# A change to a kernel

A Trainium2 kernel in raw Bass. Each change is traced through the code before it is run; then its result is given, and at the end why.

## The inputs

From the reference program:

~~~python
kernel_name = 'mk_gps_d1_gnn_r8_1ba78e'
~~~

The reference program's inputs, by name, type and shape:

~~~text
x: float32 [1250, 1024]
src: int32 [20000]
dst: int32 [20000]
L0_gnn_W_self0: float32 [1024, 1024]
L0_gnn_W_neigh0: float32 [1024, 1024]
L0_gnn_b0: float32 [1024]
L0_gnn_W_self1: float32 [1024, 1024]
L0_gnn_W_neigh1: float32 [1024, 1024]
L0_gnn_b1: float32 [1024]
L0_mix_Wq: float32 [1024, 1024]
L0_mix_bq: float32 [1024]
L0_mix_Wk: float32 [1024, 1024]
L0_mix_bk: float32 [1024]
L0_mix_Wv: float32 [1024, 1024]
L0_mix_bv: float32 [1024]
L0_mix_Wo: float32 [1024, 1024]
L0_mix_bo: float32 [1024]
L0_ffn_w_gate: float32 [384, 1024]
L0_ffn_w_up: float32 [384, 1024]
L0_ffn_w_down: float32 [1024, 384]
~~~

## The kernel

This version passes the check below. Parts that the changes do not touch are left out, as marked.

~~~python
from contextlib import ExitStack
import concourse.bass as bass
from concourse import mybir
F32 = mybir.dt.float32
F16 = mybir.dt.float16
I32 = mybir.dt.int32
ALU = mybir.AluOpType
ACT = mybir.ActivationFunctionType
AX = mybir.AxisListType
ABSMAX = bass.bass_isa.ReduceOp.max
P = 128
MAGIC = 1.5 * 2.0 ** 23
XSCALE = 1024.0
S_H, MAX_S, S_FW, Q_X, Q_U, Q_G, Q_GS, Q_O, S_DN, TMP, TMP2, DFAC, INV_O, INV_S = (
    0, 1, 2, 4, 6, 8, 10, 12, 14, 16, 18, 20, 21, 22)
WO_, WN0, WN1, WS1 = range(4)
X2, MG, MGS, MU, MO = range(5)
class Steps:
    def __init__(self, eng, sem):
        self.eng, self.sem, self.k = eng, sem, 0
    def __call__(self, ins):
        self.k += 1
        ins.then_inc(self.sem, 1)
        self.eng.wait_ge(self.sem, self.k)
def build(nc, x, src, dst, Ws0, Wn0, b0, Ws1, Wn1, b1, Wq, bq, Wk, bk, Wv, bv, Wo, bo, wgate, wup, wdown, out):
    N, D = x.shape
    E = src.shape[0]
    I = wup.shape[0]
    KC = D // P
    NT = 10
    TP = N // NT
    NP = N + 6
    ET, EP = 160, E // 160
    EH = ET // 2
    NPC = 8
    CPP = ET // NPC
    CELLS = P * 12240
    NZ = 6
    IC = I // P
    BLK = 32
    NBLK = D // BLK
    NF = 3 * IC
    HD = D // 2
    NR = 4
    NCOLS = [(a, min(a + 512, N)) for a in range(0, N, 512)]
    FCOLS = [(a, a + 2 * TP) for a in range(0, N, 2 * TP)]
    NR_F = len(FCOLS)
    UG = [(m, r) for m in (1, 0) for r in range(NR_F)]
    OCOLS = [(0, TP), (TP, 4 * TP), (4 * TP, N)]
    assert E % ET == 0 and D % P == 0 and I % P == 0 and N % NT == 0 and EP == TP and (N + 3) * N <= CELLS
    ctx = ExitStack()
    with ctx:
        top = [16512]
        def region(nbytes):
            at = top[0]
            top[0] += -(-nbytes // 32) * 32
            assert top[0] <= 229312, top[0]
            return at
        def size(shape, dt):
            n = 4 if dt in (F32, I32) else 2
            for s in shape[1:]:
                n *= s
            return n
        def sb(name, shape, dt, offset=None):
            if offset is None:
                offset = region(size(shape, dt))
            return nc.alloc_sbuf_tensor_at(name, shape, dt, offset=offset)
        class Area:
            def __init__(self, at, end):
                self.at, self.end = at, end
            def __call__(self, name, shape, dt):
                t = nc.alloc_sbuf_tensor_at(name, shape, dt, offset=self.at)
                self.at += -(-size(shape, dt) // 64) * 64
                assert self.at <= self.end, (name, self.at - self.end)
                return t
        RA = region(40192)
        RB = region(40960)
        RC = region(40960)
        RD = region(NT * NP * 2)
        RF = region(NR * 4096)
        RE = region(2 * 16384)
        RG = region(10240)
        RZ = top[0]
        xnT = sb("xnT", [P, KC, 2, NP], F16, RA)
        hT = sb("hT", [P, KC, 2, NP], F16, RA)
        x2nT = sb("x2nT", [P, KC, N], F32, RA)
# ... lines 87 to 89 left out
        VT = sb("VT", [P, KC, 2, NP], F16, RB)
        P16 = sb("P16", [P, NT, 2, D], F16, RB)
        codeT = sb("codeT", [P, KC, 2, N], F16, RB)
        whl = sb("whl", [P, 4, 2, KC, P], F16, RC)
        T = sb("T", [P, 2, N], F32, RC + 16384)
# ... lines 95 to 97 left out
        AT = sb("AT", [P, NT, NP], F16, RD)
        raw = sb("raw", [P, NR, D], F32, RF)
        xs2 = sb("xs2", [P, 2, D], F32, RF)
        U = sb("U", [P, IC * N], F32, RD)
        G = sb("G", [P, IC * N], F32, RD + 15008)
# ... lines 103 to 131 left out
        bias = const("bias", [P, 4, KC], F32)
# ... lines 133 to 149 left out
        sv = const("sv", [P, 24], F32)
        kv = const("kv", [P, 4], F32)
        omax = const("omax", [P, 3, NR_F * IC], F32)
        neg_magic = const("neg_magic", [P, 1], F32)
        pos_magic = const("pos_magic", [P, 1], F32)
# ... lines 155 to 162 left out
        s_ug = const("s_ug", [P, NF], F32)
# ... lines 164 to 169 left out
        ps = ctx.enter_context(nc.psum_tensor("ps", [P, 4096], F32))
        ps16 = ps[:, :].bitcast(F16)
        def bank(b, n=1):
            return ps[:, b * 512:(b + n) * 512]
        def acc(par):
            return ps[:, par * 1536:par * 1536 + 1536]
        s_scr = nc.dram_tensor("s_scratch", (D, N), F32, kind="Internal").ap()
        diag_scr = nc.dram_tensor("diag_scratch", (P * (P + 1),), F32, kind="Internal").ap()
        key_scr = nc.dram_tensor("key_scratch", (E,), F32, kind="Internal").ap()
        at_scr = [nc.dram_tensor(f"at_scratch{b}", (CELLS, 1), F32, kind="Internal").ap() for b in range(2)]
        w_scr = nc.dram_tensor("w_scratch", (NF, P, 2 * D), F16, kind="Internal").ap()
        def sem(name):
            return ctx.enter_context(nc.semaphore(name))
# ... lines 183 to 197 left out
        dve_step, act_step, pool_step = sem("dve_step"), sem("act_step"), sem("pool_step")
# ... lines 199 to 219 left out
        fw_max, fw_all, fw_s, fw_hi, fwt_done, fwt_free = (
            sem(n) for n in ("fw_max", "fw_all", "fw_s", "fw_hi", "fwt_done", "fwt_free"))
        ag1_done, ag1_half, ag1_free = sem("ag1_done"), sem("ag1_half"), sem("ag1_free")
        v2_ok, std2_ok, ln2_ok, xs2_ok, xt2_done, xt2_free = (
            sem(n) for n in ("v2_ok", "std2_ok", "ln2_ok", "xs2_ok", "xt2_done", "xt2_free"))
        qx_ok, s_ug_ok, c_lin, c_hi, c_lo = (sem(n) for n in ("qx_ok", "s_ug_ok", "c_lin", "c_hi", "c_lo"))
        ug_done, ug_free = sem("ug_done"), [sem("ug_free0"), sem("ug_free1")]
        g_step, g_round, gs_step, gs_round, u_step, u_round, o_step, o_round = (
            sem(n) for n in ("g_step", "g_round", "gs_step", "gs_round", "u_step", "u_round", "o_step", "o_round"))
        gate_ok, sig_ok, o_code, o_hi, o_lo = (sem(n) for n in ("gate_ok", "sig_ok", "o_code", "o_hi", "o_lo"))
        dn_done, dn_free = sem("dn_done"), sem("dn_free")
        def acc_of(c):
            return acc(c % 2)
        def turned_to(t):
            return bank(6 if t % 2 == 0 else 4, 2)
        NORMED = ((0, 2), (2, 5), (5, 8), (8, NT))
        TOGETHER = [(0, 0, 2), (0, 2, 6)] + [(g, 0, 4) for g in range(1, KC)]
        def sums_of(n):
            g, a, b = TOGETHER[n]
            at_n = bank(3) if n == 0 else bank(7)[:, 8 * (n % 2):8 * (n % 2) + 8]
            return at_n[:, a:b]
        def w_sums_of(w):
            return bank(7)[:, 32 + KC * w:32 + KC * (w + 1)]
        XW = (Wq, Wk, Wv, Ws0)
        MW = {WN0: Wn0, WO_: Wo, WN1: Wn1, WS1: Ws1}
        BQ, BK, BV, B0 = range(4)
        ring, at = [], {}
        def enter(*entry):
            at[entry] = len(ring)
            ring.append(entry)
        for i in range(4):
# ... lines 251 to 261 left out
        def behind(n, t, *entry):
            enter(*entry)
            jobs.setdefault((n, t), []).append(entry)
# ... lines 265 to 287 left out
        def landed(eng, r):
            eng.wait_ge(raw_in[r % NR], 16 * (r // NR + 1))
        def worked(eng, r):
            eng.wait_ge(raw_free[r % NR], r // NR + 1)
        def ffn_chunk(j):
            if j < IC:
                return wdown.rearrange("(t p) i -> p t i", p=P)[:, :, j * P:(j + 1) * P]
            m, b = divmod(j - IC, IC)
            return (wup, wgate)[m][b * P:(b + 1) * P, :].rearrange("p (k n) -> p k n", n=P)
        DEG_TILE = 34
        W_SUMS = {9: WN0, 29: WN1, 40: WS1}
        HALVES = ((WO_, 0), (WO_, 1), (WN0, 0), (WN0, 1), (WN1, 0), (WN1, 1), (WS1, 0), (WS1, 1))
        def half_bank(i):
            return bank((i + 5) % 6)
        def ag1_banks(t, h, n=1):
            return bank(2 * ((t + 1) % 3) + h, n)
        PART_TILE = {14 + 2 * s: s for s in range(NT)}
        def part_of(s):
            return (1, s) if s < 6 else (0, s - 6)
        def half_index(w, part):
            return HALVES.index((w, part))
        def w9(j, *of):
            return w_last[:, of[0], of[1]] if j == NF - 1 else w8[:, j, of[0], of[1]]
        SPLIT = TP // 16 * 16
        def load_rows(sp, tile, of, t, done):
            if t + 1 < NT:
                sp.dma_start(tile[:, t, :], of[t * TP:t * TP + P, :]).then_inc(done, 32)
            else:
                sp.dma_start(tile[:SPLIT, t, :], of[t * TP:t * TP + SPLIT, :]).then_inc(done, 16)
                sp.dma_start(tile[SPLIT:TP, t, :], of[t * TP + SPLIT:(t + 1) * TP, :]).then_inc(done, 16)
        def chunks(buf):
            return buf[:, :].rearrange("p (c n) -> p c n", c=IC)
        def cols(c):
            return slice(c * N, (c + 1) * N)
        def rows(t):
            return slice(t * TP, (t + 1) * TP)
        block = ctx.enter_context(nc.Block())
        @block.sync
        def _(sp):
# ... lines 327 to 356 left out
            with nc.allow_non_contiguous_dma(reason="biases, a feature on each partition"):
                for n, b in enumerate((bq, bk, bv, b0)):
                    sp.dma_start(bias[:, n, :], b.rearrange("(k p) -> p k", p=P)).then_inc(bias_in, 16)
            ahead = [NR]
            def load_ahead(n):
                for _ in range(n):
                    if ahead[0] < len(ring):
                        load(ahead[0])
                        ahead[0] += 1
            def load_keys(p):
                if p >= 2:
                    sp.wait_ge(key_used, p - 1)
                sp.dma_start(key_b[:, p % 2, :],
                             key_scr[p * CPP * EP:(p + 1) * CPP * EP].partition_broadcast(P)).then_inc(key_in[p % 2], 16)
# ... lines 371 to 376 left out
            def store_s(g):
                sp.wait_ge(xn_free[1], 2 * g + 2)
                sp.dma_start(s_scr[g * P:(g + 1) * P, :], (S_a, S_b)[g % 2][:, :]).then_inc(s_out[g % 2], 16)
# ... lines 380 to 395 left out
            def after_tile(n, t):
                load_ahead(len(jobs.get((n, t), ())))
            def reload_s(g):
                if g == 0:
                    sp.wait_ge(mm_free, 20)
                elif g == 1:
                    sp.wait_ge(mm_done, 40)
                else:
                    sp.wait_ge(t_ok, g - 1)
                sp.dma_start((S_b, S_c)[g % 2][:, :], s_scr[g * P:(g + 1) * P, :]).then_inc(s_in[g % 2], 16)
# ... lines 406 to 434 left out
        def _(pool):
# ... lines 436 to 448 left out
            pool.iota(spare_c[:, :], pattern=[[1, 1]], base=N * N, channel_multiplier=1,
                      allow_small_or_imprecise_dtypes=True).then_inc(pads_set, 1)
            pool.memset(zeros[:, :], 0.0).then_inc(zeros_set, 1)
            def whole(e):
                pool.wait_ge(all_max, e + 1)
                pool.partition_all_reduce(ag[:, e:e + 1], am[:, e:e + 1], P, ABSMAX).then_inc(all_done, 1)
            def ffn_max(j):
                pool.wait_ge(fw_max, j + 1)
                pool.partition_all_reduce(ag_fw[:, j:j + 1], am_fw[:, j:j + 1], P, ABSMAX).then_inc(fw_all, 1)
# ... lines 458 to 475 left out
            def load_parts(s):
                q, k = part_of(s)
                if s == 0:
                    for b in range(2):
                        pool.wait_ge(scattered[b], 16 * (ET // 2))
                elif s == 6:
                    pool.wait_ge(b1_ok, NT)
                else:
                    pool.wait_ge(at_ok, s)
                for b in range(2):
                    pool.dma_start(parts[q][:, b, 0:N],
                                 at_scr[b][s * TP * N:(s * TP + P) * N, :].rearrange("(p n) o -> p (n o)", n=N)
                                 ).then_inc(parts_in[q], 16)
            load_parts(0)
            pool.wait_ge(b1_in, 16)
            for t in range(NT):
                pool.wait_ge(mm_free, NT + t + 1)
                pool.tensor_tensor(x_acc[:TP, t, :], x_acc[:TP, t, :], b1_b[:TP, :], ALU.add).then_inc(b1_ok, 1)
                if t in (4, 6, 8):
                    load_parts(t // 2 - 1)
            for s in range(4, NT):
                load_parts(s)
            for j in range(NF):
                ffn_max(j)
            for e in (X2, MG, MGS, MU, MO):
                whole(e)
        @block.scalar
        def _(act):
            steps = Steps(act, act_step)
            act.wait_ge(diag_set, 1)
            act.dma_start(diag_scr.rearrange("(p c) -> p c", p=P), diagonal[:, :]).then_inc(diag_out, 16)
            act.wait_ge(diag_out, 16)
            act.dma_start(ident32[:, :], diag_scr[0:P * P].rearrange("(p c) -> p c", p=P)).then_inc(ident_in, 16)
            def deviations(n):
                a, b = NORMED[n]
                act.wait_ge(var_ok, b)
                act.activation(ln[:TP, 1, a:b], ln[:TP, 0, a:b], ACT.Sqrt).then_inc(std_ok, 1)
            def xn_tile(t):
                act.wait_ge(ln_ok, 1 + [a <= t < b for a, b in NORMED].index(True))
                if t >= 2:
                    act.wait_ge(xt_done, t - 1)
                act.activation(xs[:TP, t % 2, :], x_all[:TP, t, :], ACT.Identity, bias=ln[:TP, 3, t:t + 1],
                               scale=ln[:TP, 0, t:t + 1]).then_inc(xs_ok, 1)
            def turned_hi(t):
                act.wait_ge(xt_done, t + 1)
                if t == 0:
                    act.wait_ge(pads_set, 2)
                act.activation(xnT[:, :, 0, rows(t)], turned_to(t).rearrange("p (k n) -> p k n", n=P)[:, :, 0:TP],
                               ACT.Copy).then_inc(xt_hi, 1)
# ... lines 525 to 541 left out
            def chunk_hi(g, i):
                c = 4 * g + i
                act.wait_ge(scale_ok, g + 2 if g > 0 else 1 + i // 2)
                if g > 0:
                    act.wait_ge(xn_done, c - 3)
                act.activation(whl[:, i, 0, :, :].rearrange("p k n -> p (k n)"), raw[:, at["chunk", g, i] % NR, :], ACT.Copy,
                               scale=sc[:, g % 2, i:i + 1]).then_inc(w_hi, 1)
            def half_hi(w, part, j):
                r = at["half", w, part, j]
# ... lines 551 to 566 left out
            def ffn_hi(j):
                r = at["ffn", j]
                act.wait_ge(fw_s, j + 1)
                if j > 0:
                    act.wait_ge(fwt_done, j)
                act.activation(fw16[:, 0, :, :].rearrange("p k n -> p (k n)"), raw[:, r % NR, :], ACT.Copy,
                               scale=sv[:, S_FW:S_FW + 1]).then_inc(fw_hi, 1)
            def job(entry):
                kind, *of = entry
# ... lines 576 to 586 left out
            def v_high(g):
                act.wait_ge(v_ready, g + 1)
                act.activation(VT[:, g, 0, 0:N], Qs[:, :], ACT.Copy).then_inc(v_hi, 1)
            def s_out_tile(g):
                act.wait_ge(xn_done, 4 * g + 4)
                if g >= 2:
                    act.wait_ge(s_out[g % 2], 16 * (g // 2))
                act.activation((S_a, S_b)[g % 2][:, :], acc_of(4 * g + 3)[:, 0:N], ACT.Identity,
                               bias=bias[:, B0, g:g + 1],
                               scale=inv[:, g % 2, 3:4]).then_inc(xn_free[1], 1)
            deviations(0)
            xn_tile(0)
# ... lines 599 to 627 left out
            for g in range(KC):
# ... lines 629 to 632 left out
                act.activation(Qs[:, :], acc_of(4 * g)[:, 0:N], ACT.Identity,
                               bias=bias[:, BQ, g:g + 1], scale=inv[:, par, 0:1]).then_inc(xn_free[0], 1)
                if g + 1 < KC:
                    norms(g + 2, range(4))
# ... lines 637 to 642 left out
                act.activation(T[:, 0, :], acc_of(4 * g + 1)[:, 0:N], ACT.Identity,
                               bias=bias[:, BK, g:g + 1], scale=inv[:, par, 1:2]).then_inc(xn_free[1], 1)
                act.wait_ge(k_min, g + 1)
                act.activation(T[:, 1, :], T[:, 1, :], ACT.Exp).then_inc(k_exp, 1)
# ... lines 647 to 659 left out
            def behind_tile(i):
                for entry in jobs.get(divmod(i, NT), ()):
                    job(entry)
            for i in range(20):
# ... lines 664 to 666 left out
                behind_tile(i)
            def p_high(i, scale):
                h, t = divmod(i % 20, NT)
                act.wait_ge(mm_done, i + 1)
                act.activation(P16[:TP, t, 0, h * HD:(h + 1) * HD], half_bank(i)[:TP, :], ACT.Copy,
                               scale=scale).then_inc(p_hi, 1)
            for i in range(20, 40):
                p_high(i, 2.0 ** -15)
# ... lines 675 to 684 left out
            def second_norm(t):
                act.wait_ge(ln2_ok, t + 1)
                if t >= 2:
                    act.wait_ge(xt2_done, t - 1)
                act.activation(xs2[:TP, t % 2, :], x_acc[:TP, t, :], ACT.Identity, bias=ln[:TP, 3, t:t + 1],
                               scale=ln[:TP, 2, t:t + 1]).then_inc(xs2_ok, 1)
            def turned_x2(t):
                act.wait_ge(xt2_done, t + 1)
                act.activation(x2nT[:, :, rows(t)],
                               bank(6, 2).rearrange("p (k n) -> p k n", n=P)[:, :, 0:TP],
                               ACT.Copy).then_inc(xt2_free, 1)
            def code_high(r):
                a, b = FCOLS[r]
                act.wait_ge(c_lin, r + 1)
                act.activation(codeT[:, :, 0, a:b], x2nT[:, :, a:b], ACT.Identity,
                               bias=neg_magic[:, :]).then_inc(c_hi, 1)
            for t in range(NT):
                act.wait_ge(v2_ok, t + 1)
                act.activation(ln[:TP, 1, t:t + 1], ln[:TP, 0, t:t + 1], ACT.Sqrt).then_inc(std2_ok, 1)
                second_norm(t)
                if t + 1 < NT:
                    turned_x2(t)
            code_high(0)
            turned_x2(NT - 1)
            for r in range(1, NR_F):
                code_high(r)
            def ug_out(n):
                m, r = UG[n]
                lo, hi = FCOLS[r]
                act.wait_ge(ug_done, n + 1)
                for b in range(IC):
                    last = act.activation((U, G)[m][:, b * N + lo:b * N + hi],
                                          acc(n % 2)[:, b * 512:b * 512 + hi - lo],
                                          ACT.Copy, scale=s_ug[:, IC + IC * m + b:IC + IC * m + b + 1])
                last.then_inc(ug_free[n % 2], 1)
            act.wait_ge(s_ug_ok, 1)
            for n in range(NR_F):
                ug_out(n)
            def round_code(buf, s, sem_out):
                act.activation(buf, buf, ACT.Identity, bias=pos_magic[:, :], scale=sv[:, s + 1:s + 2]).then_inc(sem_out, 1)
            act.wait_ge(g_step, 1)
            for c in range(1, IC):
                round_code(G[:, cols(c)], Q_G, g_round)
            for c in range(IC):
                act.wait_ge(gate_ok, c + 1)
                steps(act.activation(Sg[:, cols(c)], G[:, cols(c)], ACT.Sigmoid))
                act.activation(Sg[:, cols(c)], Sg[:, cols(c)], ACT.Identity, bias=pos_magic[:, :],
                               scale=65536.0).then_inc(sig_ok, 1)
                ug_out(NR_F + c)
            act.wait_ge(gs_step, 1)
            for c in range(1, IC):
                round_code(G[:, cols(c)], Q_GS, gs_round)
            ug_out(2 * NR_F - 2)
            ug_out(2 * NR_F - 1)
            act.wait_ge(u_step, 1)
            for c in range(1, IC):
                round_code(U[:, cols(c)], Q_U, u_round)
            act.wait_ge(o_step, 1)
            for r, (a, b) in enumerate(OCOLS):
                if r == 0:
                    act.wait_ge(o_code, 1)
                else:
                    act.activation(chunks(G)[:, :, a:b], chunks(G)[:, :, a:b], ACT.Identity, bias=pos_magic[:, :],
                                   scale=sv[:, Q_O + 1:Q_O + 2]).then_inc(o_round, 1)
                    act.wait_ge(o_round, r)
                act.activation(o16[:, :, 0, a:b], chunks(G)[:, :, a:b], ACT.Identity,
                               bias=neg_magic[:, :]).then_inc(o_hi, 1)
        @block.tensor
        def _(pe):
            pe.wait_ge(ident_in, 16)
            def turn_xn(t):
                pe.wait_ge(xs_ok, t + 1)
                if t >= 2:
                    pe.wait_ge(xt_free, t - 1)
                for k in range(KC):
                    mm = pe.transpose(turned_to(t)[:, k * P:k * P + TP], xs[:TP, t % 2, k * P:(k + 1) * P],
                                      ident32[:TP, :TP])
                mm.then_inc(xt_done, 1)
            def sums(n):
                g, a, b = TOGETHER[n]
                pe.wait_ge(squares_ok, n + 1)
                if n == 0:
                    pe.wait_ge(pads_set, 1)
                elif n >= 3:
                    pe.wait_ge(scale_ok, n - 1)
                pe.matmul(sums_of(n), ones32[:, :], nq[:, g % 2, a:b], start=True, stop=True).then_inc(sums_ok, 1)
            def w_sums(w):
                worked(pe, at["norm", w, KC - 1])
                pe.matmul(w_sums_of(w), ones32[:, :], mw[:, w, :], start=True, stop=True).then_inc(w_sums_ok, 1)
            def columns(c, n, k0=0, k1=KC):
                i = c % 4
                a, b = NCOLS[n]
                for k in range(k0, k1):
                    for wp, ap in ((0, 0), (0, 1), (1, 0)):
                        mm = pe.matmul(acc_of(c)[:, a:b], whl[:, i, wp, k, :], xnT[:, k, ap, a:b],
                                       start=(k == 0 and wp == 0 and ap == 0), stop=(k == KC - 1 and wp == 1))
                return mm
            def product(c):
                i = c % 4
                worked(pe, at["chunk", c // 4, i])
                if c >= 2:
                    pe.wait_ge(xn_free[c % 2], c // 2)
                for k in range(KC):
                    for wp, ap in ((0, 0), (0, 1), (1, 0)):
                        for a, b in NCOLS:
                            mm = pe.matmul(acc_of(c)[:, a:b], whl[:, i, wp, k, :], xnT[:, k, ap, a:b],
                                           start=(k == 0 and wp == 0 and ap == 0), stop=(k == KC - 1 and wp == 1))
                mm.then_inc(xn_done, 1)
            def degrees(a, b):
                for s in range(NT):
                    for c in range(a, b, 512):
                        d = min(c + 512, b)
                        mm = pe.matmul(bank(6, 2)[:, c - a:d - a], ones16[:TP, :], AT[:TP, s, c:d],
                                       start=(s == 0), stop=(s == NT - 1))
                mm.then_inc(deg_done, 1)
# ... lines 800 to 834 left out
            def turn_ffn(j):
                r = at["ffn", j]
                worked(pe, r)
                if j == 0:
                    pe.wait_ge(so_ok, WS1 + 1)
                else:
                    pe.wait_ge(fwt_free, j)
                for part in range(2):
                    for k in range(KC):
                        o = 6 * 1024 + part * D + k * P
                        mm = pe.transpose(ps16[:, o:o + P], fw16[:, part, k, :], ident16[:, :])
                mm.then_inc(fwt_done, 1)
# ... lines 847 to 903 left out
            def turn_x2(t):
                pe.wait_ge(xs2_ok, t + 1)
                if t == 0:
                    pe.wait_ge(fwt_free, NF)
                else:
                    pe.wait_ge(xt2_free, t)
                for k in range(KC):
                    mm = pe.transpose(bank(6, 2)[:, k * P:k * P + TP], xs2[:TP, t % 2, k * P:(k + 1) * P],
                                      ident32[:TP, :TP])
                mm.then_inc(xt2_done, 1)
            for t in range(NT):
# ... lines 915 to 918 left out
                for h in range(2):
                    for s in range(NT):
                        for part in range(2):
                            mm = pe.matmul(ag1_banks(t, h), AT[:TP, s, t * TP:t * TP + P],
                                           P16[:TP, s, part, h * HD:(h + 1) * HD],
                                           start=(s == 0 and part == 0), stop=(s == NT - 1 and part == 1))
                    if h == 0 and t == NT - 1:
                        mm.then_inc(ag1_half, 1)
                mm.then_inc(ag1_done, 1)
                if t > 0:
                    turn_x2(t - 1)
            pe.wait_ge(ag1_free, NT + 1)
            for n, (m, r) in enumerate(UG):
                if n == 1:
                    turn_x2(NT - 1)
                lo, hi = FCOLS[r]
                pe.wait_ge(c_lo, r + 1)
                if n >= 2:
                    pe.wait_ge(ug_free[n % 2], n // 2)
                for b in range(IC):
                    if r == 0:
                        pe.wait_ge(w9_in[IC + IC * m + b], 16)
                    for k in range(KC):
                        for wp, ap in ((0, 0), (0, 1), (1, 0)):
                            mm = pe.matmul(acc(n % 2)[:, b * 512:b * 512 + hi - lo],
                                           w9(IC + IC * m + b, wp, slice(k * P, (k + 1) * P)),
                                           codeT[:, k, ap, lo:hi], start=(k == 0 and wp == 0 and ap == 0),
                                           stop=(k == KC - 1 and wp == 1))
                mm.then_inc(ug_done, 1)
            pe.wait_ge(ug_free[0], NR_F)
            pe.wait_ge(ug_free[1], NR_F)
            for j in range(IC):
                pe.wait_ge(w9_in[j], 16)
            for r, (a, b) in enumerate(OCOLS):
                pe.wait_ge(o_lo, r + 1)
                for t in range(a // TP, b // TP):
                    wide = P if b == N or (t + 1) * TP < b else TP
                    for c in range(2):
# ... lines 957 to 959 left out
                        for k in range(IC):
                            for ap, wp in ((0, 0), (0, 1), (1, 0)):
                                mm = pe.matmul(bank(i % 6)[:wide, :], o16[:, k, ap, t * TP:t * TP + wide],
                                               w9(k, wp, slice(c * HD, (c + 1) * HD)),
                                               start=(k == 0 and wp == 0 and ap == 0),
                                               stop=(k == IC - 1 and ap == 1))
                        mm.then_inc(dn_done, 1)
        @block.vector
        def _(dve):
# ... lines 969 to 971 left out
            def x_stats(t):
                dve.wait_ge(x_in[t], 32)
                for h in range(2):
                    last = dve.bn_stats(stats2[:TP, h, :], x_all[:TP, t, h * HD:(h + 1) * HD])
                steps(last)
                steps(dve.bn_aggr(mv[:TP, t, :], stats2[:TP, :, :].rearrange("p a b -> p (a b)")))
                dve.tensor_scalar(ln[:TP, 0, t:t + 1], mv[:TP, t, 1:2], 1e-5, None, ALU.add).then_inc(var_ok, 1)
            def x_scale(n):
                a, b = NORMED[n]
                dve.wait_ge(std_ok, n + 1)
                steps(dve.reciprocal(ln[:TP, 2, a:b], ln[:TP, 1, a:b]))
                steps(dve.tensor_scalar(ln[:TP, 0, a:b], ln[:TP, 2, a:b], XSCALE, None, ALU.mult))
                dve.scalar_tensor_tensor(ln[:TP, 3, a:b], mv[:TP, a:b, 0], -1.0, ln[:TP, 0, a:b], ALU.mult,
                                         ALU.mult).then_inc(ln_ok, 1)
            def pow2(to, of, tmp, top=8192.0):
                steps(dve.tensor_scalar(tmp, of, 1e-30, None, ALU.max))
                steps(dve.tensor_scalar(tmp.bitcast(I32), tmp.bitcast(I32), 0x7F800000, 0x7F800000,
                                        ALU.bitwise_and, ALU.bitwise_xor))
                steps(dve.tensor_scalar(to, tmp, top, None, ALU.mult))
            def pow2_norm(to, of, tmp):
                steps(dve.tensor_scalar(tmp, of, 1e-30, None, ALU.max))
                steps(dve.tensor_scalar(tmp.bitcast(I32), tmp.bitcast(I32), 1, 0x007FFFFF,
                                        ALU.logical_shift_right, ALU.bitwise_or))
                steps(dve.tensor_scalar(tmp.bitcast(I32), tmp.bitcast(I32), 0x7FFFFFFF, None, ALU.bitwise_xor))
                steps(dve.tensor_scalar(to, tmp, 2.0 ** -50, None, ALU.mult))
# ... lines 997 to 1010 left out
            def chunk_lo(g, i):
                c = 4 * g + i
                dve.wait_ge(w_hi, c + 1)
                dve.scalar_tensor_tensor(whl[:, i, 1, :, :].rearrange("p k n -> p (k n)"), raw[:, at["chunk", g, i] % NR, :],
                                         sc[:, g % 2, i:i + 1], whl[:, i, 0, :, :].rearrange("p k n -> p (k n)"),
                                         ALU.mult, ALU.subtract).then_inc(raw_free[at["chunk", g, i] % NR], 1)
            def turned_lo(t):
                dve.wait_ge(xt_hi, t + 1)
                dve.tensor_tensor(xnT[:, :, 1, rows(t)], turned_to(t).rearrange("p (k n) -> p k n", n=P)[:, :, 0:TP],
                                  xnT[:, :, 0, rows(t)], ALU.subtract).then_inc(xt_free, 1)
            def cells(p):
                if p == 0:
# ... lines 1023 to 1036 left out
            def counts(s):
                q, k = part_of(s)
                if s == 6:
                    dve.wait_ge(at_ok, 6)
                dve.wait_ge(parts_in[q], 32 * (k + 1))
                dve.tensor_tensor(AT[:, s, 0:N], parts[q][:, 0, 0:N], parts[q][:, 1, 0:N], ALU.add).then_inc(at_ok, 1)
                if s == NT - 1:
                    dve.memset(AT[:, :, N:NP], 0.0).then_inc(at_ok, 1)
# ... lines 1045 to 1078 left out
            def degrees(a, b, n):
                dve.wait_ge(deg_done, n)
                dve.tensor_scalar(dinvb[:, a:b], bank(6, 2)[:, 0:b - a], 1.0, None, ALU.max).then_inc(deg_free, 1)
            def q_part(g):
                dve.wait_ge(xn_free[0], 2 * g + 1)
                dve.tensor_scalar(T[:, 1, :], Qs[:, :], 0.0, None, ALU.min).then_inc(q_min, 1)
                dve.wait_ge(q_exp, g + 1)
                steps(dve.tensor_scalar(T[:, 1, :], T[:, 1, :], 1.0, 1.0, ALU.subtract, ALU.add))
                steps(dve.scalar_tensor_tensor(Qs[:, :], Qs[:, :], 0.0, T[:, 1, :], ALU.max, ALU.add))
            def k_part(g):
                dve.wait_ge(xn_free[1], 2 * g + 1)
                dve.tensor_scalar(T[:, 1, :], T[:, 0, :], 0.0, None, ALU.min).then_inc(k_min, 1)
                dve.wait_ge(k_exp, g + 1)
                steps(dve.tensor_scalar(T[:, 1, :], T[:, 1, :], 1.0, 1.0, ALU.subtract, ALU.add))
                steps(dve.scalar_tensor_tensor(T[:, 0, :], T[:, 0, :], 0.0, T[:, 1, :], ALU.max, ALU.add,
                                               accum_out=kv[:, 0:1]))
                steps(dve.tensor_scalar(T[:, 1, :], Qs[:, :], kv[:, 0:1], 1e-6, ALU.mult, ALU.add))
                dve.reciprocal(T[:, 1, 0:640], T[:, 1, 0:640])
            def v_part(g):
                dve.wait_ge(xn_done, 4 * g + 3)
                dve.scalar_tensor_tensor(T[:, 0, :], acc_of(4 * g + 2)[:, 0:N], inv[:, g % 2, 2:3], T[:, 0, :], ALU.mult,
                                         ALU.mult, accum_out=kv[:, 1:2]).then_inc(xn_free[0], 1)
                dve.reciprocal(T[:, 1, 640:N], T[:, 1, 640:N])
                dve.wait_ge(xn_free[0], 2 * g + 2)
                steps(dve.scalar_tensor_tensor(kv[:, 2:3], kv[:, 0:1], bias[:, BV, g:g + 1], kv[:, 1:2],
                                               ALU.mult, ALU.add))
                steps(dve.tensor_scalar(kv[:, 3:4], kv[:, 2:3], sV[:, g:g + 1], None, ALU.mult))
                dve.scalar_tensor_tensor(Qs[:, :], Qs[:, :], kv[:, 3:4], T[:, 1, :], ALU.mult,
                                         ALU.mult).then_inc(v_ready, 1)
            def v_low(g):
                dve.wait_ge(v_hi, g + 1)
                dve.tensor_tensor(VT[:, g, 1, 0:N], Qs[:, :], VT[:, g, 0, 0:N], ALU.subtract).then_inc(v_lo, 1)
            def weight_scale(w):
                dve.wait_ge(w_sums_ok, w + 1)
# ... lines 1113 to 1142 left out
            def ffn_split(j):
# ... lines 1144 to 1148 left out
                steps(dve.tensor_reduce(am1[:, :], bm[:, :], AX.X, ALU.max))
                dve.tensor_tensor(am_fw[:, j:j + 1], am_fw[:, j:j + 1], am1[:, :], ALU.max).then_inc(fw_max, 1)
                steps(dve.tensor_scalar(bs[:, :], bm[:, :], 1 / 7.0, 1e-12, ALU.mult, ALU.max))
                steps(dve.reciprocal(bi[:, :], bs[:, :]))
# ... lines 1153 to 1160 left out
                dve.scalar_tensor_tensor(fw16[:, 1, :, :].rearrange("p k n -> p (k n)"), flat,
                                         sv[:, S_FW:S_FW + 1], fw16[:, 0, :, :].rearrange("p k n -> p (k n)"),
                                         ALU.mult, ALU.subtract).then_inc(raw_free[r % NR], 1)
            def ffn_turned(j):
                dve.wait_ge(fwt_done, j + 1)
                if j > 0:
                    dve.wait_ge(wst_out, 16 * j)
                dve.tensor_copy(wst[:, :, :].rearrange("p s d -> p (s d)"),
                                ps16[:, 6 * 1024:8 * 1024]).then_inc(fwt_free, 1)
            scaled = set()
            def job(entry):
                kind, *of = entry
                if kind == "half":
                    if of[0] not in scaled:
                        scaled.add(of[0])
                        weight_scale(of[0])
                    half_lo(*of)
                elif kind == "ffn":
                    ffn_split(*of)
# ... lines 1180 to 1204 left out
            def turned(i):
                if i - 1 in turn_at:
                    ffn_turned(turn_at[i - 1])
            def behind_tile(i):
                for entry in jobs.get(divmod(i, NT), ()):
                    job(entry)
            def mix_in(i):
                dve.wait_ge(mm_done, i + 1)
                dve.wait_ge(bo_in, 16)
                b = half_bank(i)[:TP, :]
                h = i // NT
                dve.scalar_tensor_tensor(b, b, sv[:TP, INV_O:INV_O + 1], bo_b[:TP, h * HD:(h + 1) * HD], ALU.mult,
                                         ALU.add).then_inc(m1_ok, 1)
            def mix_out(i):
                h, t = divmod(i, NT)
                to = x_acc[:TP, t, h * HD:(h + 1) * HD]
                dve.wait_ge(gelu_ok, i + 1)
                dve.wait_ge(xacc_in[t], 32)
                dve.tensor_tensor(to, half_bank(i)[:TP, :], to, ALU.add).then_inc(mm_free, 1)
# ... lines 1224 to 1230 left out
            mix_out(19)
            def p_low(i, scale):
                h, t = divmod(i % 20, NT)
                at_p = slice(h * HD, (h + 1) * HD)
                dve.wait_ge(p_hi, i - 19)
                dve.scalar_tensor_tensor(P16[:TP, t, 1, at_p], half_bank(i)[:TP, :], scale, P16[:TP, t, 0, at_p],
                                         ALU.mult, ALU.subtract).then_inc(mm_free, 1)
            for i in range(20, 40):
                p_low(i, 2.0 ** -15)
# ... lines 1240 to 1262 left out
            def h_low(g):
                dve.wait_ge(hh_ok, g + 1)
                dve.scalar_tensor_tensor(hT[:, g, 1, 0:N], Tg[:, g % 2, :], 0.0, hT[:, g, 0, 0:N], ALU.max,
                                         ALU.subtract).then_inc(hl_ok, 1)
            for g in range(KC):
                dve.wait_ge(ag_done, g + 1)
                if g == 0:
                    dve.memset(hT[:, :, :, N:NP], 0.0)
                par = (g + 1) % 2
                dve.tensor_tensor(Tg[:, g % 2, :], acc(par)[:, 0:N], dinvb[:, :], ALU.mult).then_inc(ag_free[par], 1)
                dve.wait_ge(ag_free[par], g // 2 + 1)
                dve.wait_ge(s_in[g % 2], 16 * (g // 2 + 1))
# ... lines 1275 to 1278 left out
                if g >= KC - IC:
                    r = at["down", g - (KC - IC)]
                    landed(dve, r)
                    dve.tensor_reduce(am3[:, g - (KC - IC):g - (KC - IC) + 1], raw[:, r % NR, :], AX.X, ALU.max,
                                      apply_absolute_value=True).then_inc(raw_free[r % NR], 1)
                if g + 1 < KC:
                    h_low(g)
# ... lines 1286 to 1310 left out
                def add_mean(h, n):
                    part = x_acc[:TP, t, h * HD:(h + n) * HD]
                    return dve.scalar_tensor_tensor(part, ag1_banks(t, h, n)[:TP, :], dcol[:TP, t:t + 1], part,
                                                    ALU.mult, ALU.add)
# ... lines 1315 to 1347 left out
            steps(dve.tensor_tensor(amax2[:TP, :, 0:NT], amax2[:TP, :, 0:NT],
                                    ln[:TP, 3, :].unsqueeze(1).to_broadcast([TP, 2, NT]), ALU.add))
            def whole_max(e, of, axes=AX.X):
                dve.tensor_reduce(am[:, e:e + 1], of, axes, ALU.max, apply_absolute_value=True).then_inc(all_max, 1)
                dve.wait_ge(all_done, e + 1)
            def code_step(e, of, s, times, sem_out, axes=AX.X):
                whole_max(e, of, axes)
                steps(dve.tensor_scalar(sv[:, s:s + 1], ag[:, e:e + 1], 1 / 32767.0, 1e-12 * times, ALU.mult, ALU.max))
                dve.reciprocal(sv[:, s + 1:s + 2], sv[:, s:s + 1]).then_inc(sem_out, 1)
                dve.wait_ge(sem_out, 1)
            def code(buf, s, rounded=False):
                if not rounded:
                    steps(dve.tensor_scalar(buf, buf, sv[:, s + 1:s + 2], MAGIC, ALU.mult, ALU.add))
            code_step(X2, amax2[:, :, 0:NT], Q_X, 1.0, qx_ok, AX.XY)
            def code_lin(r):
                a, b = FCOLS[r]
                dve.wait_ge(xt2_free, 2 * (r + 1))
                dve.tensor_scalar(x2nT[:, :, a:b], x2nT[:, :, a:b], sv[:, Q_X + 1:Q_X + 2], MAGIC, ALU.mult,
                                  ALU.add).then_inc(c_lin, 1)
            def code_low(r):
                a, b = FCOLS[r]
                dve.wait_ge(c_hi, r + 1)
                dve.scalar_tensor_tensor(codeT[:, :, 1, a:b], x2nT[:, :, a:b], MAGIC, codeT[:, :, 0, a:b],
                                         ALU.subtract, ALU.subtract).then_inc(c_lo, 1)
            code_lin(0)
            dve.tensor_scalar(s_ug[:, :], i_fw[:, :], sv[:, Q_X:Q_X + 1], None, ALU.mult).then_inc(s_ug_ok, 1)
            for r in range(NR_F):
                if r + 1 < NR_F:
                    code_lin(r + 1)
                code_low(r)
            def max_of(buf, c):
                return dve.tensor_reduce(omax[:, 2, c:c + 1], buf[:, cols(c)], AX.X, ALU.max,
                                         apply_absolute_value=True)
            def ug_max(n):
                m, r = UG[n]
                lo, hi = FCOLS[r]
                dve.wait_ge(ug_free[n % 2], n // 2 + 1)
                return dve.tensor_reduce(omax[:, m, IC * r:IC * (r + 1)], chunks((U, G)[m])[:, :, lo:hi], AX.X,
                                         ALU.max, apply_absolute_value=True)
            for n in range(NR_F):
                last = ug_max(n)
            steps(last)
            code_step(MG, omax[:, 1, :], Q_G, 1.0, g_step)
            for c in range(IC):
                if c > 0:
                    dve.wait_ge(g_round, c)
                code(G[:, cols(c)], Q_G, rounded=c > 0)
                dve.tensor_scalar(G[:, cols(c)], G[:, cols(c)], MAGIC, sv[:, Q_G:Q_G + 1], ALU.subtract,
                                  ALU.mult).then_inc(gate_ok, 1)
            dve.wait_ge(gate_ok, IC)
            dve.memset(o16[:, :, :, N:NP], 0.0)
            for c in range(IC):
                dve.wait_ge(sig_ok, c + 1)
                steps(dve.tensor_scalar(Sg[:, cols(c)], Sg[:, cols(c)], MAGIC + 65535.0, MAGIC, ALU.min, ALU.max))
                steps(dve.scalar_tensor_tensor(G[:, cols(c)], Sg[:, cols(c)], MAGIC, G[:, cols(c)], ALU.subtract,
                                               ALU.mult))
                last = max_of(G, c)
                ug_max(NR_F + c)
            steps(last)
            code_step(MGS, omax[:, 2, 0:IC], Q_GS, 65536.0, gs_step)
            for c in range(IC):
                if c > 0:
                    dve.wait_ge(gs_round, c)
                code(G[:, cols(c)], Q_GS, rounded=c > 0)
                steps(dve.tensor_scalar(G[:, cols(c)], G[:, cols(c)], MAGIC, None, ALU.subtract))
            ug_max(2 * NR_F - 2)
            steps(ug_max(2 * NR_F - 1))
            code_step(MU, omax[:, 0, :], Q_U, 1.0, u_step)
            steps(dve.tensor_scalar(sv[:, TMP:TMP + 1], sv[:, Q_GS:Q_GS + 1], sv[:, Q_U:Q_U + 1], 1 / 65536.0,
                                    ALU.mult, ALU.mult))
            steps(dve.tensor_scalar(sv[:, TMP2:TMP2 + 1], sv[:, TMP:TMP + 1], 1 / 32767.0, None, ALU.mult))
            for c in range(IC):
                if c > 0:
                    dve.wait_ge(u_round, c)
                code(U[:, cols(c)], Q_U, rounded=c > 0)
                steps(dve.scalar_tensor_tensor(G[:, cols(c)], U[:, cols(c)], MAGIC, G[:, cols(c)], ALU.subtract,
                                               ALU.mult))
                last = max_of(G, c)
            steps(last)
            whole_max(MO, omax[:, 2, 0:IC])
            steps(dve.tensor_scalar(sv[:, Q_O:Q_O + 1], ag[:, MO:MO + 1], sv[:, TMP2:TMP2 + 1], 1e-12,
                                    ALU.mult, ALU.max))
            steps(dve.reciprocal(sv[:, TMP2:TMP2 + 1], sv[:, Q_O:Q_O + 1]))
            dve.tensor_scalar(sv[:, Q_O + 1:Q_O + 2], sv[:, TMP2:TMP2 + 1], sv[:, TMP:TMP + 1], None,
                              ALU.mult).then_inc(o_step, 1)
            dve.wait_ge(o_step, 1)
            def o_low(r):
                a, b = OCOLS[r]
                dve.wait_ge(o_hi, r + 1)
                dve.scalar_tensor_tensor(o16[:, :, 1, a:b], chunks(G)[:, :, a:b], MAGIC, o16[:, :, 0, a:b],
                                         ALU.subtract, ALU.subtract).then_inc(o_lo, 1)
            a, b = OCOLS[0]
            dve.tensor_scalar(chunks(G)[:, :, a:b], chunks(G)[:, :, a:b], sv[:, Q_O + 1:Q_O + 2], MAGIC, ALU.mult,
                              ALU.add).then_inc(o_code, 1)
            steps(dve.tensor_scalar(sv[:, S_DN:S_DN + 1], i_fw[:, 0:1], sv[:, Q_O:Q_O + 1], None, ALU.mult))
            for r in range(len(OCOLS)):
                o_low(r)
            for i in range(2 * NT):
# ... lines 1446 to 1450 left out
_INS = ["x", "src", "dst", "L0_gnn_W_self0", "L0_gnn_W_neigh0", "L0_gnn_b0", "L0_gnn_W_self1",
        "L0_gnn_W_neigh1", "L0_gnn_b1", "L0_mix_Wq", "L0_mix_bq", "L0_mix_Wk", "L0_mix_bk", "L0_mix_Wv",
        "L0_mix_bv", "L0_mix_Wo", "L0_mix_bo", "L0_ffn_w_gate", "L0_ffn_w_up", "L0_ffn_w_down"]
_OUTS = [((1250, 1024), "float32")]
def kernel(**inputs):
# ... lines 1456 to 1461 left out
    for name in _INS:
        a = _np.ascontiguousarray(inputs[name])
        arrays[f"in_{name}_dram"] = a
        args.append(nc.dram_tensor(f"in_{name}_dram", a.shape, _mybir.dt.from_np(a.dtype), kind="ExternalInput").ap())
    for i, (shape, dtype) in enumerate(_OUTS):
        dt = _mybir.dt.from_np(_np.dtype(dtype))
        args.append(nc.dram_tensor(f"out_{i}_dram", shape, dt, kind="ExternalOutput").ap())
# ... lines 1469 to 1473 left out
~~~

## The check

Each version is built for the chip and then run in the instruction-level simulator with its race detector on. The run must end, and the outputs must be finite and agree with the reference within bounds. A version can fail by a data race, a semaphore race, a deadlock, NaN or inf, wrong values, a read of memory that it has not written, or a refusal by the build. The simulator fills memory that was never written with NaN and refuses most reads of bytes that still belong to an earlier tile.

## Change 1, to the kernel above

~~~diff
--- before.py
+++ after.py
@@ -46,6 +46,7 @@
     FCOLS = [(a, a + 2 * TP) for a in range(0, N, 2 * TP)]
     NR_F = len(FCOLS)
     UG = [(m, r) for m in (1, 0) for r in range(NR_F)]
+    PIECES = [(0, 0, KC // 2), (0, KC // 2, KC)] + [(r, 0, KC) for r in range(1, NR_F)]
     OCOLS = [(0, TP), (TP, 4 * TP), (4 * TP, N)]
     assert E % ET == 0 and D % P == 0 and I % P == 0 and N % NT == 0 and EP == TP and (N + 3) * N <= CELLS
     ctx = ExitStack()
@@ -226,6 +227,7 @@
         ug_done, ug_free = sem("ug_done"), [sem("ug_free0"), sem("ug_free1")]
         g_step, g_round, gs_step, gs_round, u_step, u_round, o_step, o_round = (
             sem(n) for n in ("g_step", "g_round", "gs_step", "gs_round", "u_step", "u_round", "o_step", "o_round"))
+        u_last = sem("u_last")
         gate_ok, sig_ok, o_code, o_hi, o_lo = (sem(n) for n in ("gate_ok", "sig_ok", "o_code", "o_hi", "o_lo"))
         dn_done, dn_free = sem("dn_done"), sem("dn_free")
         def acc_of(c):
@@ -497,8 +499,12 @@
                 load_parts(s)
             for j in range(NF):
                 ffn_max(j)
-            for e in (X2, MG, MGS, MU, MO):
+            for e in (X2, MG, MGS, MU):
                 whole(e)
+            c = IC - 1
+            pool.wait_ge(u_round, 1)
+            pool.tensor_tensor(G[:, cols(c)], U[:, cols(c)], G[:, cols(c)], ALU.mult).then_inc(u_last, 1)
+            whole(MO)
         @block.scalar
         def _(act):
             steps = Steps(act, act_step)
@@ -693,10 +699,11 @@
                 act.activation(x2nT[:, :, rows(t)],
                                bank(6, 2).rearrange("p (k n) -> p k n", n=P)[:, :, 0:TP],
                                ACT.Copy).then_inc(xt2_free, 1)
-            def code_high(r):
+            def code_high(n):
+                r, k0, k1 = PIECES[n]
                 a, b = FCOLS[r]
-                act.wait_ge(c_lin, r + 1)
-                act.activation(codeT[:, :, 0, a:b], x2nT[:, :, a:b], ACT.Identity,
+                act.wait_ge(c_lin, n + 1)
+                act.activation(codeT[:, k0:k1, 0, a:b], x2nT[:, k0:k1, a:b], ACT.Identity,
                                bias=neg_magic[:, :]).then_inc(c_hi, 1)
             for t in range(NT):
                 act.wait_ge(v2_ok, t + 1)
@@ -704,10 +711,11 @@
                 second_norm(t)
                 if t + 1 < NT:
                     turned_x2(t)
-            code_high(0)
+            for n in range(3):
+                code_high(n)
             turned_x2(NT - 1)
-            for r in range(1, NR_F):
-                code_high(r)
+            for n in range(3, len(PIECES)):
+                code_high(n)
             def ug_out(n):
                 m, r = UG[n]
                 lo, hi = FCOLS[r]
@@ -737,7 +745,11 @@
             ug_out(2 * NR_F - 2)
             ug_out(2 * NR_F - 1)
             act.wait_ge(u_step, 1)
-            for c in range(1, IC):
+            c = IC - 1
+            steps(act.activation(U[:, cols(c)], U[:, cols(c)], ACT.Identity, bias=pos_magic[:, :],
+                                 scale=sv[:, Q_U + 1:Q_U + 2]))
+            act.activation(U[:, cols(c)], U[:, cols(c)], ACT.Identity, bias=neg_magic[:, :]).then_inc(u_round, 1)
+            for c in range(1, IC - 1):
                 round_code(U[:, cols(c)], Q_U, u_round)
             act.wait_ge(o_step, 1)
             for r, (a, b) in enumerate(OCOLS):
@@ -932,13 +944,16 @@
                 if n == 1:
                     turn_x2(NT - 1)
                 lo, hi = FCOLS[r]
-                pe.wait_ge(c_lo, r + 1)
+                if r > 0:
+                    pe.wait_ge(c_lo, r + 2)
                 if n >= 2:
                     pe.wait_ge(ug_free[n % 2], n // 2)
                 for b in range(IC):
                     if r == 0:
                         pe.wait_ge(w9_in[IC + IC * m + b], 16)
                     for k in range(KC):
+                        if n == 0 and b == 0 and k % (KC // 2) == 0:
+                            pe.wait_ge(c_lo, k // (KC // 2) + 1)
                         for wp, ap in ((0, 0), (0, 1), (1, 0)):
                             mm = pe.matmul(acc(n % 2)[:, b * 512:b * 512 + hi - lo],
                                            w9(IC + IC * m + b, wp, slice(k * P, (k + 1) * P)),
@@ -1359,22 +1374,24 @@
                 if not rounded:
                     steps(dve.tensor_scalar(buf, buf, sv[:, s + 1:s + 2], MAGIC, ALU.mult, ALU.add))
             code_step(X2, amax2[:, :, 0:NT], Q_X, 1.0, qx_ok, AX.XY)
-            def code_lin(r):
+            def code_lin(n):
+                r, k0, k1 = PIECES[n]
                 a, b = FCOLS[r]
                 dve.wait_ge(xt2_free, 2 * (r + 1))
-                dve.tensor_scalar(x2nT[:, :, a:b], x2nT[:, :, a:b], sv[:, Q_X + 1:Q_X + 2], MAGIC, ALU.mult,
+                dve.tensor_scalar(x2nT[:, k0:k1, a:b], x2nT[:, k0:k1, a:b], sv[:, Q_X + 1:Q_X + 2], MAGIC, ALU.mult,
                                   ALU.add).then_inc(c_lin, 1)
-            def code_low(r):
+            def code_low(n):
+                r, k0, k1 = PIECES[n]
                 a, b = FCOLS[r]
-                dve.wait_ge(c_hi, r + 1)
-                dve.scalar_tensor_tensor(codeT[:, :, 1, a:b], x2nT[:, :, a:b], MAGIC, codeT[:, :, 0, a:b],
+                dve.wait_ge(c_hi, n + 1)
+                dve.scalar_tensor_tensor(codeT[:, k0:k1, 1, a:b], x2nT[:, k0:k1, a:b], MAGIC, codeT[:, k0:k1, 0, a:b],
                                          ALU.subtract, ALU.subtract).then_inc(c_lo, 1)
             code_lin(0)
             dve.tensor_scalar(s_ug[:, :], i_fw[:, :], sv[:, Q_X:Q_X + 1], None, ALU.mult).then_inc(s_ug_ok, 1)
-            for r in range(NR_F):
-                if r + 1 < NR_F:
-                    code_lin(r + 1)
-                code_low(r)
+            for n in range(len(PIECES)):
+                if n + 1 < len(PIECES):
+                    code_lin(n + 1)
+                code_low(n)
             def max_of(buf, c):
                 return dve.tensor_reduce(omax[:, 2, c:c + 1], buf[:, cols(c)], AX.X, ALU.max,
                                          apply_absolute_value=True)
@@ -1411,17 +1428,25 @@
                 code(G[:, cols(c)], Q_GS, rounded=c > 0)
                 steps(dve.tensor_scalar(G[:, cols(c)], G[:, cols(c)], MAGIC, None, ALU.subtract))
             ug_max(2 * NR_F - 2)
-            steps(ug_max(2 * NR_F - 1))
+            lo, hi = FCOLS[NR_F - 1]
+            dve.wait_ge(ug_done, 2 * NR_F)
+            steps(dve.tensor_reduce(omax[:, 0, IC * (NR_F - 1):], acc(1).rearrange("p (b n) -> p b n", n=512)[:, :, 0:hi - lo],
+                                    AX.X, ALU.max, apply_absolute_value=True))
+            steps(dve.tensor_tensor(omax[:, 0, IC * (NR_F - 1):], omax[:, 0, IC * (NR_F - 1):], s_ug[:, IC:2 * IC],
+                                    ALU.mult))
             code_step(MU, omax[:, 0, :], Q_U, 1.0, u_step)
             steps(dve.tensor_scalar(sv[:, TMP:TMP + 1], sv[:, Q_GS:Q_GS + 1], sv[:, Q_U:Q_U + 1], 1 / 65536.0,
                                     ALU.mult, ALU.mult))
             steps(dve.tensor_scalar(sv[:, TMP2:TMP2 + 1], sv[:, TMP:TMP + 1], 1 / 32767.0, None, ALU.mult))
             for c in range(IC):
-                if c > 0:
-                    dve.wait_ge(u_round, c)
-                code(U[:, cols(c)], Q_U, rounded=c > 0)
-                steps(dve.scalar_tensor_tensor(G[:, cols(c)], U[:, cols(c)], MAGIC, G[:, cols(c)], ALU.subtract,
-                                               ALU.mult))
+                if c + 1 < IC:
+                    if c > 0:
+                        dve.wait_ge(u_round, c + 1)
+                    code(U[:, cols(c)], Q_U, rounded=c > 0)
+                    steps(dve.scalar_tensor_tensor(G[:, cols(c)], U[:, cols(c)], MAGIC, G[:, cols(c)], ALU.subtract,
+                                                   ALU.mult))
+                else:
+                    dve.wait_ge(u_last, 1)
                 last = max_of(G, c)
             steps(last)
             whole_max(MO, omax[:, 2, 0:IC])
~~~

### Trace

1. The hunks in order.
 - `PIECES` is a new list, and `u_last` a new semaphore.
 - Pool: `whole(MU)`, then a wait on `u_round`, a product of U and G chunk IC-1 into G with `u_last`, then `whole(MO)`.
 - ACT: `code_high` goes by pieces, three before `turned_x2(NT - 1)` and the rest after.
 - ACT: the U rounding starts with chunk IC-1 in two activations, then `range(1, IC - 1)`.
 - PE: the `c_lo` waits become r + 2, with two waits inside unit 0.
 - DVE: `code_lin` and `code_low` go by pieces.
 - DVE: `steps(ug_max(2 * NR_F - 1))` is replaced by a wait on `ug_done`, a reduction of PSUM `acc(1)` (banks 3 to 5) and a multiply by `s_ug[:, IC:2 * IC]`.
 - DVE: the U loop takes chunk IC-1 from Pool and waits `u_round` at c + 1.

2. Sizes. The output is 1250 by 1024, so N=1250, D=1024, KC=8, TP=125 and NR_F=5. `acc` spans 1536 columns and is indexed by `b * 512` for b below IC; the UG schedule `ug_out(NR_F + c)` followed by units 8 and 9 gives IC=3. `PIECES` has 6 entries: (0,0,4), (0,4,8), (1,0,8) to (4,0,8).

3. Can the piece pipeline stall? DVE runs lin0, lin1, low0, lin2, low1, lin3, low2, lin4, low3, lin5, low4, low5. ACT runs high0, high1, high2, `turned_x2(9)`, high3, high4, high5. high2 needs `c_lin` 3, from lin2, which follows low0 and so only `c_hi` 1. lin5 has r=4 and needs `xt2_free` 10, from `turned_x2(9)`. That needs PE's `turn_x2(9)` at n=1, after unit 0, which needs `c_lo` 1 and 2. low0 and low1 need only high0 and high1. No cycle appears.

4. Does PE read the right codes? Unit 0 waits `c_lo` 1 at k=0 and 2 at k=4, in block b=0; pieces 0 and 1 cover k 0:4 and 4:8 of columns 0:250. Unit 1 waits 3, which is low2 (r=1). Unit 4 waits 6, which is low5 (r=4). Unit 5 has r=0 and no wait, but PE has already passed 6. DVE alone increments `c_lo`. The slices of pieces 0 and 1 are disjoint in k, and piece 2 has other columns, so an activation on one piece does not touch the bytes of the next lin. This part closes.

5. Pool's product: are its operands ready and legal? G and U are fp32 SBUF, not PSUM, so Pool may read them. Pool waits `u_round` 1. ACT's first increment comes from chunk 2's second activation, and ACT had passed `u_step`, which DVE raised after its last write to G in the GS loop. DVE waits `u_last` 1 before `max_of(G, 2)`. `whole(MO)` waits `all_max` 5, raised after that, and Pool has finished the product in its queue before DVE can raise it. No cycle.

6. `u_round` counts: ACT raises 1 for chunk 2 and 2 for chunk 1. DVE at c=1 waits 2, and at c=2 waits `u_last`. One engine increments, so the wait meets the intended increment. The chunk 2 value is round(U·scale + MAGIC) - MAGIC, then times G, the same product as before.

7. Is the new maximum the same number? `s_ug[:, IC:2 * IC]` holds the scales that `ug_out(9)` uses for m=0, one for each b. The reduction gives [P, 3], the slot `omax[:, 0, 12:15]` is [P, 3], and rounding a product by a positive scale is monotone. The wait `ug_done` 10 covers PE's writes. PE's next write to banks 3 to 5 is in the down product, after `o_lo` 1, which DVE raises later in its queue, past `steps`. The value closes.

8. Who else uses banks 3 to 5 at that point? ACT's `ug_out(9)` also does `act.wait_ge(ug_done, n + 1)`, which is 10, and reads `acc(n % 2)` = `acc(1)`. DVE reads the same banks over all partitions after `dve.wait_ge(ug_done, 2 * NR_F)`. Is there a wait between the two? DVE's preceding `ug_max(8)` waits `ug_free[0]` 5, i.e. `ug_out(8)` only. ACT waits for nothing from DVE before its reads. Both readers are released by the same increment. The Trainium skill's "PSUM — Partial Sum Buffer" page says that two engines on one bank and quadrant collide, reads against reads included, and that colliding reads return wrong data. This is a bank conflict that nothing orders.

9. The removed `ug_max(9)` also carried `dve.wait_ge(ug_free[1], 5)`. What does DVE then use to know that U is complete? `ug_out(9)` writes `U[:, b * N + 1000:b * N + 1250]` for b=0,1,2 and raises `ug_free[1]` to 5. DVE's last wait on that semaphore is now `ug_max(7)`, value 4. After the PSUM reduction DVE waits on its own steps, on `all_done` 4 and on `u_step`, its own. Pool's `whole(MU)` waits only `all_max`, from DVE. No ACT increment enters that chain.

10. First trip of the U loop, c=0: there is no `u_round` wait, and `code(U[:, cols(0)], Q_U, rounded=False)` reads and rewrites `U[:, 0:1250]`. Columns 1000:1250 are ACT's output in `ug_out(9)`, b=0. Nothing orders the write before this read and rewrite. In time ACT will often be ahead, since DVE passes a Pool all-reduce first, but that is timing and not an order. At c=1 the wait for `u_round` 2 does bring ACT's queue in, too late for chunk 0.

11. ACT's own chunk 2: it reads `U[:, cols(2)]`, which its `ug_out(9)` wrote, after `u_step` only. `u_step` no longer implies that `ug_free[1]` reached 5, so this same-engine read after write has also lost its completion wait. It is a smaller matter beside step 10.

12. Weighing: the piecewise coding, the counts and the Pool product hold. Two uses without an order stand on every schedule: ACT and DVE reading banks 3 to 5 together, and DVE touching U chunk 0 without waiting for `ug_out(9)`. The bank conflict is met first and the U race shortly after; both are the same class. Values would probably come out close, so the race detector is the expected reporter.

Verdict before the run: it fails with a data race (chance of passing: 4 in 100).

### Result

The version failed with a data race.

~~~text
PsumBankConflict: PSUM bank conflict (core 0): Activation READ(ps) and the earlier DVE READ(ps) both use PSUM bank 3, partitions 0-31, and nothing orders them: the earlier instruction is DVE instruction #1009 and engine Activation is only synchronized with DVE instructions through #1003.
Prior Instruction I-10705 : DVE TensorReduce wait:S[ug_done]>=10 out=[dt.float32@omax_115_set+12:[[45, 128], [1, 3]]] in=[dt.float32@ps_set+1536:[[4096, 128], [512, 3], [1, 250]]] op=AluOpType.max axis=AxisListType.X apply_absolute_value=True  update:S[dve_step]++1
Current Instruction I-2119 : ACT Activation wait:S[ug_done]>=10 out=[dt.float32@U_66_set+1000:[[3750, 128], [1, 250]]] in=[dt.float32@ps_set+1536:[[4096, 128], [1, 250]], 0, dt.float32@s_ug_126_set+3:[[9, 128], [1, 1]], 0] func=ActivationFunctionType.Copy 
~~~

## Trying a fix

Step 8 found this fault: DVE instruction #1009, the TensorReduce, and ACT's I-2119 in `ug_out(9)` share the wait `ug_done` 10 and bank 3, while Activation knows DVE only through #1003. Steps 9 to 11 name the lost `ug_free[1]` order, mended too.

~~~diff
--- before.py
+++ after.py
@@ -228,5 +228,5 @@
         g_step, g_round, gs_step, gs_round, u_step, u_round, o_step, o_round = (
             sem(n) for n in ("g_step", "g_round", "gs_step", "gs_round", "u_step", "u_round", "o_step", "o_round"))
-        u_last = sem("u_last")
+        u_last, u_peak = sem("u_last"), sem("u_peak")
         gate_ok, sig_ok, o_code, o_hi, o_lo = (sem(n) for n in ("gate_ok", "sig_ok", "o_code", "o_hi", "o_lo"))
         dn_done, dn_free = sem("dn_done"), sem("dn_free")
@@ -744,6 +744,8 @@
                 round_code(G[:, cols(c)], Q_GS, gs_round)
             ug_out(2 * NR_F - 2)
+            act.wait_ge(u_peak, 1)
             ug_out(2 * NR_F - 1)
             act.wait_ge(u_step, 1)
+            act.wait_ge(ug_free[1], NR_F)
             c = IC - 1
             steps(act.activation(U[:, cols(c)], U[:, cols(c)], ACT.Identity, bias=pos_magic[:, :],
@@ -1431,6 +1433,7 @@
             lo, hi = FCOLS[NR_F - 1]
             dve.wait_ge(ug_done, 2 * NR_F)
-            steps(dve.tensor_reduce(omax[:, 0, IC * (NR_F - 1):], acc(1).rearrange("p (b n) -> p b n", n=512)[:, :, 0:hi - lo],
-                                    AX.X, ALU.max, apply_absolute_value=True))
+            dve.tensor_reduce(omax[:, 0, IC * (NR_F - 1):], acc(1).rearrange("p (b n) -> p b n", n=512)[:, :, 0:hi - lo],
+                              AX.X, ALU.max, apply_absolute_value=True).then_inc(u_peak, 1)
+            dve.wait_ge(u_peak, 1)
             steps(dve.tensor_tensor(omax[:, 0, IC * (NR_F - 1):], omax[:, 0, IC * (NR_F - 1):], s_ug[:, IC:2 * IC],
                                     ALU.mult))
@@ -1439,4 +1442,5 @@
                                     ALU.mult, ALU.mult))
             steps(dve.tensor_scalar(sv[:, TMP2:TMP2 + 1], sv[:, TMP:TMP + 1], 1 / 32767.0, None, ALU.mult))
+            dve.wait_ge(ug_free[1], NR_F)
             for c in range(IC):
                 if c + 1 < IC:
~~~

`u_peak` makes ACT read banks 3 to 5 only after DVE's reduction; the maximum still comes from PSUM before the copy. `ug_free[1]` reaches 5 through units 1, 3, 5, 7 and 9, so both new waits can be met and order U for both engines. The reduction needs only `ug_out(8)` and PE, so no cycle forms. The remaining risks are one more semaphore and a fault in the Pool product or later that the stop hid. Chance of passing: 88 in 100.

The patched version passed the check.

The pass confirms that the added order satisfies the check; the patched version was not run on a chip. It cures both faults and keeps the PSUM maximum. It gives up the overlap of the last U copy with DVE's reduction. The two `ug_free[1]` waits were not tested alone. The forecast's "needs only `ug_out(8)` and PE" is too narrow: DVE's queue also passes `gs_round` and `all_done` first. A wait on `ug_free[1]` before the reduction was another place.

## Why change 1 failed

The Trainium skill's "PSUM — Partial Sum Buffer" page asks for an order between engines on one bank and quadrant, reads included; it measured status 1004 and wrong data. A chip would be harmed whenever the two engines read one bank and quadrant at the same time. Before the change, `ug_max(2 * NR_F - 1)` read U in SBUF after `ug_free[1]` reached 5. Reading U instead of PSUM kept DVE off the banks, and the wait ordered the finished U before `u_step`; a buffer's user needs its writer's completion.

The trace in hindsight. The verdict was right, and step 8 decided it. One sentence of step 8 is false as written: ACT does wait for DVE before its reads, at `act.wait_ge(gs_step, 1)`. That wait does not cover the reduction, so the step's conclusion stands. The result settles that the bank conflict is reported first, as step 12 ranked it. The fault of steps 9 to 11 was not reported by any run; the code supports it, and the patched version orders U for DVE and ACT. The pieces and Pool's product stay in the patched version, which passed. Step 12's remark that values would come out close was a guess that no run shows.

To carry over. When a reduction is moved from an SBUF copy back to its PSUM source, check that something orders the reduction against the copy on every bank and quadrant that both engines read, since reads by two engines also collide. List as well what the removed wait on the copy had ordered for later users of the SBUF buffer.
